# A change to a kernel

A Trainium2 kernel in raw Bass for eight cores. Each change is traced through the code before it is run; then its result is given, and at the end why.

## The inputs

From the reference program:

~~~python
kernel_name = 'mk_prb_d1_jaxref_1024_f3efc2'
def setup_inputs(seed: int = 0):
    np.random.seed(seed)
    _w = jnp.asarray
    def _L0_attn_setup():
        import jax, jax.numpy as jnp
        import numpy as np
        NUM_HEADS = 16
        DIM = 1024
        HARMONICS = 32
        B, L = (2, 2048)
        def holo_linear(x, basis, phase, amp):
            resonance = jnp.einsum('bli,hi->blh', x, basis)
            w = amp * jnp.cos(phase)
            return jnp.einsum('blh,oh->blo', resonance, w)
        key = jax.random.key(seed)
        ks = jax.random.split(key, 13)
        two_pi = 2.0 * np.pi
        def make_proj(k0, k1):
            basis = jax.random.normal(k0, (HARMONICS, DIM), dtype=jnp.float32)
            basis = basis / jnp.linalg.norm(basis, axis=1, keepdims=True)
            phase = jax.random.normal(k1, (DIM, HARMONICS), dtype=jnp.float32) * two_pi
            amp = jnp.ones((DIM, HARMONICS), dtype=jnp.float32) / HARMONICS
            return (basis, phase, amp)
        x = jax.random.normal(ks[0], (B, L, DIM), dtype=jnp.float32)
        bq, pq, aq = make_proj(ks[1], ks[2])
        bk, pk, ak = make_proj(ks[3], ks[4])
        bv, pv, av = make_proj(ks[5], ks[6])
        bo, po, ao = make_proj(ks[7], ks[8])
        return {'x': x, 'basis_q': bq, 'phase_q': pq, 'amp_q': aq, 'basis_k': bk, 'phase_k': pk, 'amp_k': ak, 'basis_v': bv, 'phase_v': pv, 'amp_v': av, 'basis_o': bo, 'phase_o': po, 'amp_o': ao}
    _L0_attn_in = _L0_attn_setup()
    def _L0_ffn_setup():
        import jax, jax.numpy as jnp
        import numpy as np
        B, S, D = (1, 2048, 1024)
        E, K, F = (8, 2, 1408)
        NS = 2
        SCALE = 2.5
        def _swiglu_mlp(x, wg, wu, wd):
            return jax.nn.silu(x @ wg) * (x @ wu) @ wd
        key = jax.random.key(seed)
        ks = jax.random.split(key, 8)
        s = 0.02
        return {'hidden_states': jax.random.normal(ks[0], (B, S, D), jnp.float32), 'gate_w': jax.random.normal(ks[1], (E, D), jnp.float32) * s, 'w_gate': jax.random.normal(ks[2], (E, D, F), jnp.float32) * s, 'w_up': jax.random.normal(ks[3], (E, D, F), jnp.float32) * s, 'w_down': jax.random.normal(ks[4], (E, F, D), jnp.float32) * s, 'sw_gate': jax.random.normal(ks[5], (D, F * NS), jnp.float32) * s, 'sw_up': jax.random.normal(ks[6], (D, F * NS), jnp.float32) * s, 'sw_down': jax.random.normal(ks[7], (F * NS, D), jnp.float32) * s}
    _L0_ffn_in = _L0_ffn_setup()
    _d = {
        "L0_attn_x": _L0_attn_in["x"],
        "L0_attn_basis_q": _L0_attn_in["basis_q"],
        "L0_attn_phase_q": _L0_attn_in["phase_q"],
        "L0_attn_amp_q": _L0_attn_in["amp_q"],
        "L0_attn_basis_k": _L0_attn_in["basis_k"],
        "L0_attn_phase_k": _L0_attn_in["phase_k"],
        "L0_attn_amp_k": _L0_attn_in["amp_k"],
        "L0_attn_basis_v": _L0_attn_in["basis_v"],
        "L0_attn_phase_v": _L0_attn_in["phase_v"],
        "L0_attn_amp_v": _L0_attn_in["amp_v"],
        "L0_attn_basis_o": _L0_attn_in["basis_o"],
        "L0_attn_phase_o": _L0_attn_in["phase_o"],
        "L0_attn_amp_o": _L0_attn_in["amp_o"],
        "L0_ffn_gate_w": _L0_ffn_in["gate_w"],
        "L0_ffn_w_gate": _L0_ffn_in["w_gate"],
        "L0_ffn_w_up": _L0_ffn_in["w_up"],
        "L0_ffn_w_down": _L0_ffn_in["w_down"],
        "L0_ffn_sw_gate": _L0_ffn_in["sw_gate"],
        "L0_ffn_sw_up": _L0_ffn_in["sw_up"],
        "L0_ffn_sw_down": _L0_ffn_in["sw_down"],
    }
    _x0 = _d["L0_attn_x"]
    _d["L0_attn_x"] = jax.random.normal(jax.random.fold_in(jax.random.key(seed), 1), (8, 2048, 1024), dtype=_x0.dtype)
    del _x0
    return _d
~~~

## The kernel

This version passes the check below. Parts that the changes do not touch are left out, as marked.

~~~python
import numpy as np
from contextlib import ExitStack
import concourse.bass as bass
import concourse.mybir as mybir
from concourse.bass_utils import run_bass_kernel_spmd
F32 = mybir.dt.float32
BF16 = mybir.dt.bfloat16
I32 = mybir.dt.int32
AF = mybir.ActivationFunctionType
ALU = mybir.AluOpType
AX = mybir.AxisListType.X
T = 2048
D = 1024
NC8 = 8
NT = 16
NTG = 4
NHEAD = 16
HARM = 32
E = 8
NFM = 11
NMOE = E * NFM
NFS = 22
NHID = NMOE + NFS
GSZ = 4
BIG = 100.0
EPS_LN = 1e-5
TWO_PI = 6.283185307179586
HALF_PI = 1.5707963267948966
INV_2PI = 1.0 / TWO_PI
PI_LO = 3.1415925
FBLK = ((0, 512), (512, 512), (1024, 384))
MT = NT
NEAR = 5
WPIECES = ((0, 1), (2, 3), (4,), (5,))
NG = NHEAD // 4
STEPS = [(qb, g, kc, pr) for qb in range(NTG) for g in range(NG)
         for kc in range(NT) for pr in range(2)]
NSTEP = len(STEPS)
NUNIT = NFS * NTG
FILL0, FILL1 = 2, 500
RK_UNIT = 4
WDA = 8
def blocks_done(s):
    return max(0, min(4 * NUNIT, (s + 1 - FILL0) * 4 * NUNIT // (FILL1 - FILL0)))
def step_of(q):
    return min(s for s in range(NSTEP) if blocks_done(s) > q)
def units_at(s, part):
    return [q // 4 for q in range(blocks_done(s - 1), blocks_done(s)) if q % 4 == part]
C_BQ, C_BK, C_BV, C_BO, C_GW, C_PH, C_AM, NPAR = 0, 256, 512, 768, 1024, 1088, 2112, 3136
SEM_NAMES = (
    "g_iota", "d_par", "v_self", "v_const", "v_cwred", "a_sin", "v_params", "v_w",
    "t_m", "v_m", "dx0", "dx1", "dx2", "dx3", "v_bn", "a_sd", "v_nb", "a_xn", "v_xnh", "g_xnl",
    "dxn0", "dxn1",
    "t_th", "t_tl", "a_fm", "a_xl", "t_g8", "v_lg", "t_k", "v_k", "t_rq", "a_rq",
    "t_qp", "a_qp", "v_cm", "t_cm", "v_mval", "t_bb", "v_bias",
    "v_sub", "a_exps", "v_comb", "v_mask", "t_rk", "v_rk", "v_addr", "v_nt", "d_ls", "d_list", "v_idx",
    "t_st", "a_exp", "t_pv", "v_pv", "v_rn", "t_ro", "a_ro",
    "dws0", "dws1", "dwd", "t_xg", "a_th", "v_h", "t_xu", "v_gl",
    "dxa", "dxb", "t_dn", "v_o", "doa", "dob",
# ... lines 60 to 63 left out
def build_nc():
    nc = bass.Bass("TRN2", target_bir_lowering=False)
    x_h = nc.dram_tensor("x", [T, D], F32, kind="ExternalInput")
    par_h = nc.dram_tensor("par", [128, NPAR], F32, kind="ExternalInput")
    w_gate_h = nc.dram_tensor("w_gate", [E, D, 1408], F32, kind="ExternalInput")
    w_up_h = nc.dram_tensor("w_up", [E, D, 1408], F32, kind="ExternalInput")
    w_down_h = nc.dram_tensor("w_down", [E, 1408, D], F32, kind="ExternalInput")
    sw_gate_h = nc.dram_tensor("sw_gate", [D, 2816], F32, kind="ExternalInput")
    sw_up_h = nc.dram_tensor("sw_up", [D, 2816], F32, kind="ExternalInput")
    sw_down_h = nc.dram_tensor("sw_down", [2816, D], F32, kind="ExternalInput")
    out_h = nc.dram_tensor("out", [T, D], F32, kind="ExternalOutput")
    xn_d = nc.dram_tensor("xn_d", [T, D], BF16, kind="Internal")
    list_d = nc.dram_tensor("list_d", [128 * 128, 2], F32, kind="Internal")
    def sb(name, shape, dtype, stack, side=None):
        if side is None:
            return stack.enter_context(nc.sbuf_tensor(name, shape, dtype))
        return stack.enter_context(nc.sbuf_tensor(name, shape, dtype, side=side))
    def pt(name, shape, dtype, stack):
        return stack.enter_context(nc.psum_tensor(name, shape, dtype))
# ... lines 83 to 87 left out
    bias128 = sb("bias128", [128, 1], F32, so)
    triu = sb("triu", [128, 128], BF16, so)
    ones_sq = sb("ones_sq", [128, 128], BF16, so)
# ... lines 91 to 148 left out
    st1p = ExitStack()
    p_th = [pt(f"p_th{b}", [128, 1024], BF16, st1p) for b in range(2)]
    p_tl = [pt(f"p_tl{b}", [128, 1024], BF16, st1p) for b in range(2)]
    p_q = [pt(f"p_q{b}", [128, 512], F32, st1p) for b in range(2)]
    p_g8 = [pt(f"p_g8{b}", [128, 512], F32, st1p) for b in range(2)]
    st1p.close()
    st1.close()
# ... lines 156 to 159 left out
    xnh_fm = sb("xnh_fm", [128, NC8 * T], BF16, st_x)
    st_x.close()
    wd_b = sb("wd_b", [128, (NFS - WDA) * D], BF16, st_g)
    sb("wd_rest", [128, NC8 * T - (NFS - WDA) * D], BF16, st_g)
    st_w = ExitStack()
    ws_g = [sb(f"ws_g{b}", [128, NC8 * 256], BF16, st_w) for b in range(2)]
    ws_u = [sb(f"ws_u{b}", [128, NC8 * 256], BF16, st_w) for b in range(2)]
    st_a = ExitStack()
    qp = sb("qp", [128, NG * T], BF16, st_a)
    resk4 = sb("resk4", [128, T], BF16, st_a)
    resv = sb("resv", [128, NT * HARM], BF16, st_a)
    gt4 = sb("gt4", [128, NG * 128], BF16, st_a)
    p_sb = [sb(f"p_sb{b}", [128, 1024], BF16, st_a) for b in range(4)]
    r_sb = sb("r_sb", [128, 512], F32, st_a)
    z_sb = sb("z_sb", [128, 512], F32, st_a)
    rz = sb("rz", [128, 512], F32, st_a)
    th = [sb(f"th{b}", [128, 512], F32, st_a) for b in range(2)]
    hg = [sb(f"hg{b}", [128, 512], F32, st_a) for b in range(2)]
    st2p = ExitStack()
    p_s = [pt(f"p_s{b}", [128, 1024], F32, st2p) for b in range(2)]
    p_pv = [pt(f"p_pv{b}", [128, 512], F32, st2p) for b in range(2)]
    p_f = [pt(f"p_f{b}", [128, 512], F32, st2p) for b in range(2)]
    st2p.close()
    st_a.close()
    st_w.close()
    st4 = ExitStack()
    x4 = [sb(f"x4_{b}", [128, D], F32, st4) for b in range(2)]
    o4 = [sb(f"o4_{b}", [128, D], F32, st4) for b in range(2)]
    st4p = ExitStack()
    p_o = [pt(f"p_o{b}", [128, 1024], F32, st4p) for b in range(2)]
    st4p.close()
    st4.close()
# ... lines 192 to 217 left out
    def v3(th):
        return th.ap().rearrange("p (i e) -> p i e", e=8)
    def b3(th16):
        return bass.AP(th16, 0, [[16, 128], [1, 16], [0, 8]])
    def fm(th, c, tg):
        return th[:, c * T + tg * 512: c * T + tg * 512 + 512]
    def expert_tiles(eng, e, count, tile, rest):
        def at(mark):
            return f"{eng.engine.name}_e{e}_{mark}"
# ... lines 227 to 255 left out
    def far_tail(eng, far):
        done = f"{eng.engine.name}_end"
        eng.br(done)
        for far_tiles in far:
            far_tiles()
        nc.switch_bb(done)
    def tile_counts(eng):
        regs = [eng.alloc_register(f"nt{e}_{eng.engine.name}") for e in range(E)]
        for e in range(E):
            eng.reg_load(regs[e], ntile[0:1, e:e + 1])
        return regs
    def slot_col(th, e, t, w=1):
        return th[:, (e * MT + t) * w:(e * MT + t + 1) * w]
    def weight_piece(e, j):
        b = e % 2
        if j < 4:
            dst, src = (weg[b], w_gate_h) if j < 2 else (weu[b], w_up_h)
            c0 = (j % 2) * 4
            return (dst.ap()[:, c0 * 1408:(c0 + 4) * 1408].rearrange("p (c f) -> p c f", c=4),
                    src[e, c0 * 128:(c0 + 4) * 128, :].rearrange("(c p) f -> p c f", p=128))
        f0, f1 = (0, 6) if j == 4 else (6, NFM)
        return (wed[b].ap()[:, f0 * D:f1 * D].rearrange("p (c f) -> p c f", c=f1 - f0),
                w_down_h[e, f0 * 128:f1 * 128, :].rearrange("(c p) f -> p c f", p=128))
    def wd_chunk(f):
        return (wd_a, f * D) if f < WDA else (wd_b, (f - WDA) * D)
    def tensor_program(te, S):
# ... lines 282 to 315 left out
        def project_k(tg):
            if tg >= 1:
                te.wait_ge(S["a_qp"], 4 * tg - 1)
            for c in range(NC8):
                mm = te.matmul(p_q[0][:, :], bask4[:, c * 128:(c + 1) * 128], fm(xnh_fm, c, tg),
                               start=(c == 0), stop=(c == NC8 - 1))
            mm.then_inc(S["t_k"], 1)
# ... lines 323 to 338 left out
        for i in range(NT):
# ... lines 340 to 354 left out
            if i >= 1:
                logits_and_v(i - 1)
            if i >= 4 and i % 4 == 0:
                project_k(i // 4 - 1)
            if i == 6:
                head_matrices()
            if i >= 7 and i % 4 == 3:
                project_q((i - 7) // 4)
        logits_and_v(NT - 1)
        project_k(NTG - 1)
        project_q(NTG - 1)
        te.wait_ge(S["v_cm"], 1)
        te.wait_ge(S["v_lg"], NT)
        for k in range(2):
            mm = te.transpose(p_g8[0][0:1, k * 128:(k + 1) * 128], cm2[:, k:k + 1], ident_f[:])
        mm.then_inc(S["t_cm"], 1)
        te.wait_ge(S["v_mval"], 1)
        te.matmul(p_g8[0][:, 256:257], onesrow[:], mval[:],
                  start=True, stop=True).then_inc(S["t_bb"], 1)
        te.wait_ge(S["v_bias"], 1)
        te.wait_ge(S["a_qp"], NG * NTG)
        def scores(s):
            qb, g, kc, pr = STEPS[s]
            if s >= 2:
                te.wait_ge(S["a_exp"], s - 1)
            for j in range(2):
                r0 = 32 * (2 * pr + j)
                mm = te.matmul(p_s[pr][:, j * 512:(j + 1) * 512],
                               resk4[r0:r0 + 32, kc * 128:(kc + 1) * 128],
                               qp[r0:r0 + 32, g * T + qb * 512:g * T + qb * 512 + 512],
                               start=True, stop=True)
            mm.then_inc(S["t_st"], 1)
        def weighted_values(s):
            qb, g, kc, pr = STEPS[s]
            te.wait_ge(S["a_exp"], s + 1)
            if kc == 0 and s >= 32:
                te.wait_ge(S["v_pv"], 4 * (s // 32 - 1) + 2 * pr + 2)
            for j in range(2):
                q = 64 * pr + 32 * j
                te.matmul(p_pv[pr][q:q + 32, :], resv[:, kc * HARM:(kc + 1) * HARM],
                          p_sb[s % 4][:, j * 512:(j + 1) * 512],
                          start=(kc == 0), stop=(kc == NT - 1))
            for j in range(2):
                q = 64 - 64 * pr + 32 * j
                mm = te.matmul(p_pv[pr][q:q + 32, :], ones_sq[:, 0:32],
                               p_sb[s % 4][:, j * 512:(j + 1) * 512],
                               start=(kc == 0), stop=(kc == NT - 1))
            mm.then_inc(S["t_pv"], 1)
        def gate_up_block(q):
            m, part = q // 4, q % 4
            f, tg = m // NTG, m % NTG
            b, f0 = (f // 2) % 2, (f % 2) * 128
            if part == 0:
                if m % 8 == 0:
                    te.wait_ge(S[f"dws{b}"], 32 * (f // 4 + 1))
                if m >= 1:
                    te.wait_ge(S["v_h"], m)
                if m == RK_UNIT:
                    te.wait_ge(S["v_mask"], 1)
                    te.matmul(p_f[0][:, 0:128], triu[:], msk[:], start=True, stop=False)
                    te.matmul(p_f[0][:, 0:128], ones_sq[:], cum2[:, 0:128],
                              start=False, stop=True)
                    te.matmul(p_f[0][:, 128:136], ones_sq[:], cum2[:, 128:136],
                              start=True, stop=True).then_inc(S["t_rk"], 1)
                    te.wait_ge(S["v_rk"], 1)
            elif part == 2 and m >= 1:
                te.wait_ge(S["v_gl"], m)
            ws = ws_g if part < 2 else ws_u
            for c in range(4 * (part % 2), 4 * (part % 2) + 4):
                mm = te.matmul(p_f[part // 2][:, :],
                               ws[b][:, c * 256 + f0:c * 256 + f0 + 128], fm(xnh_fm, c, tg),
                               start=(c == 0), stop=(c == NC8 - 1))
            if part == 1:
                mm.then_inc(S["t_xg"], 1)
            elif part == 3:
                mm.then_inc(S["t_xu"], 1)
        for s in range(NSTEP + 2):
            if s < NSTEP:
                scores(s)
            if s >= 2:
                weighted_values(s - 2)
            for q in range(blocks_done(s - 1), blocks_done(s)):
                gate_up_block(q)
        for tg in range(NTG):
            if tg == 0:
                te.wait_ge(S["v_pv"], 4 * NTG * NG)
            else:
                te.wait_ge(S["a_ro"], tg)
            te.wait_ge(S["v_rn"], NG * (tg + 1))
            for g in range(NG):
                mm = te.matmul(p_pv[0][:, :], gt4[:, g * 128:(g + 1) * 128],
                               qp[:, g * T + tg * 512:g * T + tg * 512 + 512],
                               start=(g == 0), stop=(g == NG - 1))
            mm.then_inc(S["t_ro"], 1)
        te.wait_ge(S["dwd"], 16)
        for i in range(NT):
            if i >= 2:
                te.wait_ge(S["v_o"], i - 1)
            for f in range(NFS):
                if i == 0 and f == WDA:
                    te.wait_ge(S["dwd"], 48)
                wd, off = wd_chunk(f)
                for half in range(2):
                    te.matmul(p_o[i % 2][:, half * 512:half * 512 + 512],
                              g_all[:, (i * NFS + f) * 128:(i * NFS + f + 1) * 128],
                              wd[:, off + half * 512:off + half * 512 + 512],
                              start=(f == 0), stop=False)
            if i % 4 == 0:
                te.wait_ge(S["a_ro"], i // 4 + 1)
            for half in range(2):
                mm = te.matmul(p_o[i % 2][:, half * 512:half * 512 + 512],
                               reso4[:, i * 128:(i + 1) * 128],
                               w_bd[:, half * 512:half * 512 + 512], start=False, stop=True)
            mm.then_inc(S["t_dn"], 1)
        counts = tile_counts(te)
        te.wait_ge(S["v_o"], NT)
        def x_transposes(bank, src, done):
            for c in range(NC8):
                mm = te.transpose(bank[:, c * 128:(c + 1) * 128], src[:, c * 128:(c + 1) * 128],
                                  ident_bf[:])
            mm.then_inc(done, 1)
# ... lines 476 to 478 left out
        for e in range(E):
            b = e % 2
            k0 = e * MT
            def tile(t, e=e, k0=k0, b=b):
# ... lines 483 to 490 left out
                def gate_up(blk):
                    n = 3 * k + blk
                    f0, fn = FBLK[blk]
                    if n >= 2:
                        te.wait_ge(S["a_si"], max(n - 1, 3 * k0))
                    for c in range(NC8):
                        mm = te.matmul(p_g[n % 2][:, 0:fn], xT[:, c * 128:(c + 1) * 128],
# ... lines 498 to 500 left out
                    if n >= 2:
                        te.wait_ge(S["v_g"], max(n - 1, 3 * k0))
                    if t == 0 and blk == 0:
                        te.wait_ge(S[f"dwu{b}"], 32 * (e // 2 + 1))
# ... lines 505 to 508 left out
                    mm.then_inc(S["t_u"], 1)
                def g_transposes(blk, bank):
                    te.wait_ge(S["v_g"], 3 * k + blk + 1)
                    f0, fn = FBLK[blk]
                    for q in range(fn // 128):
                        mm = te.transpose(bank[:, q * 128:(q + 1) * 128],
                                          g_tm[k % 2][:, f0 + q * 128:f0 + (q + 1) * 128],
                                          ident_bf[:])
                    mm.then_inc(S["t_gt"], 1)
                def down(lo, hi):
                    for f in range(lo, hi):
                        for half in range(2):
                            mm = te.matmul(p_y[half][:, :], gT[k % 2][:, f * 128:(f + 1) * 128],
                                           wed[b][:, f * D + half * 512:f * D + half * 512 + 512],
                                           start=(f == 0), stop=(f == NFM - 1))
                            if f == NFM - 1:
                                mm.then_inc(S["t_y"], 1)
# ... lines 526 to 529 left out
                if t >= 1:
                    te.wait_ge(S["a_x0"], min(e + 2, E))
                g_transposes(0, p_gt)
                gate_up(2)
# ... lines 534 to 558 left out
            def rest(n, e=e, k0=k0):
                te.wait_ge(S["t_y"], 2 * (k0 + n))
                if n < MT:
                    te.sem_inc(S["t_g"], 3 * (MT - n))
                    te.sem_inc(S["t_u"], 3 * (MT - n))
                    te.sem_inc(S["t_gt"], 3 * (MT - n))
                    te.sem_inc(S["t_y"], 2 * (MT - n))
                if n < MT - 1:
                    te.sem_inc(S["t_x1"], MT - 1 - n)
            far.append(expert_tiles(te, e, counts[e], tile, rest))
        far_tail(te, far)
    def vector_program(v, S):
        own = 0
        def chain(inst):
            nonlocal own
            own += 1
            inst.then_inc(S["v_self"], 1)
# ... lines 576 to 580 left out
        v.tensor_single_scalar(triu[:], iota2d[:], 0.0, ALU.is_gt)
        v.memset(ones_sq[:], 1.0).then_inc(S["v_const"], 1)
        def stats(i):
            b = i % 2
            v.wait_ge(S[f"dx{i % 4}"], 16 * (i // 4 + 1))
            chain(v.bn_stats(bst[b][:, 0:6], x_tm[i % 4][:, 0:512]))
            chain(v.bn_stats(bst[b][:, 6:12], x_tm[i % 4][:, 512:1024]))
            v.wait_ge(S["v_self"], own)
            v.bn_aggr(mv[b][:], bst[b][:]).then_inc(S["v_bn"], 1)
        def rstd_nbias(i):
            b = i % 2
            v.wait_ge(S["a_sd"], i + 1)
            if i >= 2:
                v.wait_ge(S["a_xn"], i - 1)
            chain(v.reciprocal(rstd[b][:], std[b][:]))
            v.wait_ge(S["v_self"], own)
            v.tensor_scalar(nbias[b][:], mv[b][:, 0:1], rstd[b][:], -1.0, ALU.mult,
                            ALU.mult).then_inc(S["v_nb"], 1)
        P = par[:, C_PH:C_PH + 1024]
        def cos_turns():
            v.wait_ge(S["d_par"], 16)
            chain(v.tensor_scalar(cw_t[:], P, HALF_PI, INV_2PI, ALU.add, ALU.mult))
            v.wait_ge(S["v_self"], own)
            chain(v.tensor_copy(cw_k[:], cw_t[:]))
            v.wait_ge(S["v_self"], own)
            chain(v.tensor_copy(cw_f[:], cw_k[:]))
            chain(v.tensor_single_scalar(cw_t[:], P, HALF_PI, ALU.add))
        def cos_reduce():
            v.wait_ge(S["v_self"], own)
            chain(v.scalar_tensor_tensor(cw_t[:], cw_f[:], -TWO_PI, cw_t[:], ALU.mult, ALU.add))
            v.wait_ge(S["v_self"], own)
            chain(v.tensor_single_scalar(cw_f[:], cw_t[:], PI_LO, ALU.is_gt))
            v.wait_ge(S["v_self"], own)
            chain(v.scalar_tensor_tensor(cw_t[:], cw_f[:], -TWO_PI, cw_t[:], ALU.mult, ALU.add))
        def cos_clamp():
            v.wait_ge(S["v_self"], own)
            chain(v.tensor_single_scalar(cw_f[:], cw_t[:], -PI_LO, ALU.is_lt))
            v.wait_ge(S["v_self"], own)
            chain(v.scalar_tensor_tensor(cw_t[:], cw_f[:], TWO_PI, cw_t[:], ALU.mult, ALU.add))
            v.wait_ge(S["v_self"], own)
            v.tensor_scalar(cw_t[:], cw_t[:], PI_LO, -PI_LO, ALU.min,
                            ALU.max).then_inc(S["v_cwred"], 1)
        def cos_weights():
            v.wait_ge(S["a_sin"], 1)
            v.tensor_tensor(w_bf[:], cw_f[:], par[:, C_AM:C_AM + 1024],
                            ALU.mult).then_inc(S["v_w"], 1)
        def col(c0, n):
            return par[:, c0:c0 + NC8 * n].rearrange("p (c h) -> p c h", c=NC8)
        rhs_v = rhs48.ap().rearrange("p (c h) -> p c h", c=NC8)
        def bases():
# ... lines 631 to 641 left out
            v.tensor_copy(rhs_v[:, :, 8:16],
                          gwd.ap().rearrange("p (c h) -> p c h", c=NC8)).then_inc(S["v_params"], 1)
        def matrices_out():
            v.wait_ge(S["t_m"], 2)
            v.tensor_copy(w_am[:], p_q[0][0:32, :]).then_inc(S["v_m"], 1)
            v.tensor_copy(gt4[:], p_q[1][:, :]).then_inc(S["v_m"], 1)
        def logits_out(i):
            v.wait_ge(S["t_g8"], i + 1)
            v.tensor_reduce(lg_all[:, i * 8:(i + 1) * 8],
                            bass.AP(p_g8[i % 2], 0, [[512, 128], [1, 8], [8, 2]]), AX, ALU.add)
            v.tensor_copy(resv[:, i * HARM:(i + 1) * HARM],
                          p_g8[i % 2][:, 16:48]).then_inc(S["v_lg"], 1)
        def keys_out(tg):
            v.wait_ge(S["t_k"], tg + 1)
            v.tensor_copy(resk4[:, tg * 512:(tg + 1) * 512], p_q[0][:, :]).then_inc(S["v_k"], 1)
            v.wait_ge(S["v_k"], tg + 1)
            chain(v.tensor_reduce(colmax[:, 16 + tg:17 + tg], resk4[:, tg * 512:(tg + 1) * 512],
                                  AX, ALU.max, apply_absolute_value=True))
        def query_max(tg):
            for g in range(NG):
                v.wait_ge(S["a_qp"], 4 * tg + g + 1)
                chain(v.tensor_reduce(colmax[:, 4 * tg + g:4 * tg + g + 1],
                                      qp[:, g * T + tg * 512:g * T + tg * 512 + 512],
                                      AX, ALU.max, apply_absolute_value=True))
# ... lines 666 to 704 left out
        chain(v.tensor_reduce(cm2[:, 0:1], colmax[:, 0:16], AX, ALU.max))
        v.tensor_reduce(cm2[:, 1:2], colmax[:, 16:20], AX, ALU.max).then_inc(S["v_cm"], 1)
        v.wait_ge(S["t_cm"], 1)
        chain(v.tensor_reduce(mrow[:, 0:2], p_g8[0][0:1, 0:256].rearrange("p (k t) -> p k t", k=2),
# ... lines 709 to 719 left out
        def route_shift():
            v.wait_ge(S["v_lg"], NT)
            chain(v.tensor_reduce(m16[:], v3(lg_all), AX, ALU.max))
            v.wait_ge(S["v_self"], own)
            v.tensor_tensor(v3(s_all), v3(lg_all), b3(m16), ALU.subtract).then_inc(S["v_sub"], 1)
# ... lines 725 to 762 left out
        def route_counts():
            chain(v.memset(cum2[:, 0:8], 0.0))
            v.wait_ge(S["v_self"], own)
            chain(v.tensor_copy(cum[:, 8:136], msk[:]))
            chain(v.tensor_copy(cum2[:, 8:16], msk[:, 0:8]))
            v.wait_ge(S["v_self"], own)
            chain(v.tensor_tensor(cum2[:, 16:136], cum[:, 16:136], cum[:, 8:128], ALU.add))
            v.wait_ge(S["v_self"], own)
            chain(v.tensor_copy(cum[:, 8:24], cum2[:, 8:24]))
            chain(v.tensor_tensor(cum[:, 24:136], cum2[:, 24:136], cum2[:, 8:120], ALU.add))
            v.wait_ge(S["v_self"], own)
            chain(v.tensor_copy(cum2[:, 8:40], cum[:, 8:40]))
            chain(v.tensor_tensor(cum2[:, 40:136], cum[:, 40:136], cum[:, 8:104], ALU.add))
            v.wait_ge(S["v_self"], own)
            chain(v.tensor_copy(cum[:, 8:72], cum2[:, 8:72]))
            chain(v.tensor_tensor(cum[:, 72:136], cum2[:, 72:136], cum2[:, 8:72], ALU.add))
            v.wait_ge(S["v_self"], own)
            v.tensor_copy(cum2[:, 8:136], cum[:, 8:136]).then_inc(S["v_mask"], 1)
        def route_weights():
            v.wait_ge(S["v_self"], own)
            chain(v.tensor_tensor(rw16[:], m16[:], m2_16[:], ALU.add))
            v.wait_ge(S["v_self"], own)
            chain(v.tensor_single_scalar(rw16[:], rw16[:], 1e-20, ALU.add))
            v.wait_ge(S["v_self"], own)
            chain(v.reciprocal(rw16[:], rw16[:]))
            v.wait_ge(S["v_self"], own)
            chain(v.tensor_single_scalar(rw16[:], rw16[:], 2.5, ALU.mult))
            chain(v.tensor_tensor(v3(mk1), v3(mk1), b3(m16), ALU.mult))
            chain(v.tensor_tensor(v3(mk2), v3(mk2), b3(m2_16), ALU.mult))
            v.wait_ge(S["v_self"], own)
            chain(v.tensor_tensor(comb_all[:], mk1[:], mk2[:], ALU.add))
            v.wait_ge(S["v_self"], own)
            v.tensor_tensor(slot_ent.ap().rearrange("p (i e w) -> p i e w", e=8, w=2)[:, :, :, 1],
                            v3(comb_all), b3(rw16), ALU.mult).then_inc(S["v_comb"], 1)
        def route_ranks():
            v.wait_ge(S["t_rk"], 1)
            chain(v.tensor_copy(nrow[:], p_f[0][:, 128:136]))
            v.tensor_copy(rank[:], p_f[0][:, 0:128]).then_inc(S["v_rk"], 1)
            v.wait_ge(S["v_rk"], 1)
        def route_slots():
            v.wait_ge(S["v_self"], own)
            v.wait_ge(S["g_iota"], 4)
            chain(v.tensor_tensor(spos[:], tokid[:], rank[:], ALU.subtract))
            chain(v.tensor_single_scalar(nrow_i[:], nrow[:], 127.0, ALU.add))
            v.wait_ge(S["v_self"], own)
            chain(v.tensor_tensor(v3(spos), v3(spos),
                                  bass.AP(nrow, 0, [[8, 128], [0, 16], [1, 8]]), ALU.add))
            chain(v.tensor_single_scalar(nrow_i[:], nrow_i[:], 7, ALU.arith_shift_right))
            v.wait_ge(S["v_self"], own)
            chain(v.tensor_tensor(rank[:], rank[:], spos[:], ALU.subtract))
            v.tensor_single_scalar(ntile[:], nrow_i[:], 1, ALU.max).then_inc(S["v_nt"], 1)
            v.wait_ge(S["v_self"], own)
            chain(v.tensor_tensor(rank[:], rank[:], msk[:], ALU.mult))
            v.wait_ge(S["v_self"], own)
            chain(v.tensor_tensor(spos_i[:], spos[:], rank[:], ALU.add))
            v.wait_ge(S["v_self"], own)
            chain(v.tensor_single_scalar(stile[:], spos_i[:], 7, ALU.arith_shift_right))
            chain(v.tensor_scalar(slot_addr[:], spos_i[:], 127, 7, ALU.bitwise_and,
                                  ALU.logical_shift_left))
            v.wait_ge(S["v_self"], own)
            chain(v.tensor_copy(rank[:], slot_addr[:]))
            chain(v.tensor_copy(spos[:], stile[:]))
            v.wait_ge(S["v_self"], own)
            chain(v.tensor_tensor(rank[:], rank[:], spos[:], ALU.add))
            v.wait_ge(S["v_self"], own)
            chain(v.tensor_tensor(slot_addr[:], rank[:], eoff[:], ALU.add))
            v.tensor_copy(slot_ent.ap().rearrange("p (i w) -> p i w", w=2)[:, :, 0],
                          tokid[:]).then_inc(S["v_addr"], 1)
        def swish(m):
            b = m % 2
            v.wait_ge(S["a_th"], m + 1)
            if m >= 2:
                v.wait_ge(S["v_gl"], m - 1)
            v.scalar_tensor_tensor(hg[b][:], th[b][:], 1.0, p_f[0][:, :], ALU.add,
                                   ALU.mult).then_inc(S["v_h"], 1)
        def swiglu(m):
            b, f, tg = m % 2, m // NTG, m % NTG
            v.wait_ge(S["t_xu"], m + 1)
            v.wait_ge(S["v_h"], m + 1)
            v.scalar_tensor_tensor(
                bass.AP(g_all, (4 * tg * NFS + f) * 128, [[NFS * T, 128], [NFS * 128, 4], [1, 128]]),
                hg[b].ap().rearrange("p (i t) -> p i t", i=4), 0.5,
                p_f[1].ap().rearrange("p (i t) -> p i t", i=4), ALU.mult,
                ALU.mult).then_inc(S["v_gl"], 1)
        def take_pair(n, pr):
            r0 = 64 * pr
            v.wait_ge(S["t_pv"], 32 * n + 31 + pr)
            if n >= 1:
                v.wait_ge(S["v_rn"], n)
            v.tensor_copy(r_sb[r0:r0 + 64, :], p_pv[pr][r0:r0 + 64, :]).then_inc(S["v_pv"], 1)
            v.tensor_copy(z_sb[r0:r0 + 64, :],
                          p_pv[pr][64 - r0:128 - r0, :]).then_inc(S["v_pv"], 1)
        def invert(n, part):
            v.wait_ge(S["v_pv"], 4 * n + 4)
            if n >= 1:
                v.wait_ge(S["v_rn"], n)
            chain(v.reciprocal(rz[:, part * 128:part * 128 + 128],
                               z_sb[:, part * 128:part * 128 + 128]))
        def normalise(n):
            qb, g = n // NG, n % NG
            v.wait_ge(S["v_self"], own)
            v.wait_ge(S["t_pv"], 32 * n + 32)
            v.tensor_tensor(qp[:, g * T + qb * 512:g * T + qb * 512 + 512], r_sb[:], rz[:],
                            ALU.mult).then_inc(S["v_rn"], 1)
        v.wait_ge(S["dxn0"], 128)
        v.wait_ge(S["dxn1"], 128)
        for s in range(NSTEP + 8):
            n, k = (s - 32) // 32, (s - 32) % 32
            if n >= 0:
                if k < 2:
                    take_pair(n, k)
                elif k < 6:
                    invert(n, k - 2)
                elif k == 6:
                    normalise(n)
            if s == 0:
                route_shift()
            elif s == 2:
                route_first()
            elif s == 6:
                route_second()
            elif s == 10:
                route_counts()
            elif s == 14:
                route_weights()
            if s < NSTEP:
                for m in units_at(s, 1):
                    swish(m)
                for m in units_at(s, 3):
                    swiglu(m)
            if s == step_of(4 * RK_UNIT):
                route_ranks()
            elif s == step_of(4 * RK_UNIT) + 4:
                route_slots()
        v.wait_ge(S["d_list"], 16)
        v.tensor_copy(tok_idx[:], list_sb.ap().rearrange("p (i w) -> p i w", w=2)[:, :, 0]
                      ).then_inc(S["v_idx"], 1)
        for i in range(NT):
            b = i % 2
            v.wait_ge(S["dxa"] if b == 0 else S["dxb"], 16 * (i // 2 + 1))
            if i >= 2:
                v.wait_ge(S["doa"] if b == 0 else S["dob"], 16 * (i // 2))
            v.wait_ge(S["t_dn"], i + 1)
            v.tensor_tensor(o4[b][:], x4[b][:], p_o[b][:, :], ALU.add).then_inc(S["v_o"], 1)
        counts = tile_counts(v)
        far = []
        for e in range(E):
            k0 = e * MT
            def tile(t, e=e, k0=k0):
                k = k0 + t
                def glu(blk):
                    n = 3 * k + blk
                    f0, fn = FBLK[blk]
                    v.wait_ge(S["t_u"], n + 1)
                    v.wait_ge(S["a_si"], n + 1)
                    if blk == 0 and k >= 2:
                        v.wait_ge(S["t_gt"], max(3 * (k - 1), 3 * k0))
                    v.scalar_tensor_tensor(g_tm[k % 2][:, f0:f0 + fn], silu[n % 2][:, 0:fn],
                                           list_sb[:, 2 * k + 1:2 * k + 2],
                                           p_u[n % 2][:, 0:fn],
                                           ALU.mult, ALU.mult).then_inc(S["v_g"], 1)
                def g_copy(blk, bank):
                    f0, fn = FBLK[blk]
                    v.wait_ge(S["t_gt"], 3 * k + blk + 1)
                    if blk == 0 and k >= 2:
                        v.wait_ge(S["t_y"], max(2 * (k - 1), 2 * k0))
                    v.tensor_copy(gT[k % 2][:, f0:f0 + fn], bank[:, 0:fn]).then_inc(S["v_gt"], 1)
                glu(0)
                glu(1)
# ... lines 932 to 941 left out
            def rest(n, e=e, k0=k0):
                v.wait_ge(S["v_y"], k0 + n)
                if n < MT:
                    v.sem_inc(S["v_g"], 3 * (MT - n))
                    v.sem_inc(S["v_gt"], 3 * (MT - n))
                    v.sem_inc(S["v_y"], MT - n)
            far.append(expert_tiles(v, e, counts[e], tile, rest))
        far_tail(v, far)
    def scalar_program(s, S):
        s.dma_start(par[:, :], par_h[:, :]).then_inc(S["d_par"], 16)
        s.wait_ge(S["v_const"], 1)
        def evict(i):
            b = i % 2
            s.wait_ge(S["t_th"], i + 1)
            s.activation(xnh_fm.ap().rearrange("p (c t) -> p c t", c=NC8)
                         [:, :, i * 128:(i + 1) * 128],
                         p_th[b].ap().rearrange("p (c t) -> p c t", c=NC8),
                         AF.Copy).then_inc(S["a_fm"], 1)
            s.wait_ge(S["t_tl"], i + 1)
            if i >= 2:
                s.wait_ge(S["t_g8"], i - 1)
            s.activation(xnl_t[b][:], p_tl[b][:, :], AF.Copy).then_inc(S["a_xl"], 1)
        def queries_out(tg):
            s.wait_ge(S["t_rq"], tg + 1)
            if tg >= 2:
                s.wait_ge(S["t_qp"], 4 * (tg - 1))
            s.activation(resq[tg % 2][:], p_q[1][0:HARM, :], AF.Copy).then_inc(S["a_rq"], 1)
            for g in range(NG):
                s.wait_ge(S["t_qp"], 4 * tg + g + 1)
                s.activation(qp[:, g * T + tg * 512:g * T + tg * 512 + 512], p_q[g % 2][:, :],
                             AF.Copy).then_inc(S["a_qp"], 1)
        def std_dev(i):
            s.wait_ge(S["v_bn"], i + 1)
            if i >= 2:
                s.wait_ge(S["v_nb"], i - 1)
            s.activation(std[i % 2][:], mv[i % 2][:, 1:2], AF.Sqrt,
                         bias=epsln[:]).then_inc(S["a_sd"], 1)
        std_dev(0)
        for i in range(NT):
            b = i % 2
            s.wait_ge(S["v_nb"], i + 1)
            if i >= 2:
                s.wait_ge(S["g_xnl"], i - 1)
            s.activation(xn_f[b][:], x_tm[i % 4][:], AF.Identity, scale=rstd[b][:],
                         bias=nbias[b][:]).then_inc(S["a_xn"], 1)
            if i + 1 < NT:
                std_dev(i + 1)
            if i >= 1:
                evict(i - 1)
            if i == 4:
                s.wait_ge(S["v_cwred"], 1)
                s.activation(cw_f[:], cw_t[:], AF.Sin, scale=-1.0).then_inc(S["a_sin"], 1)
            if i >= 8 and i % 4 == 0:
                queries_out((i - 8) // 4)
        evict(NT - 1)
        queries_out(NTG - 2)
        queries_out(NTG - 1)
        s.wait_ge(S["v_bias"], 1)
        for k in range(NSTEP):
            s.wait_ge(S["t_st"], k + 1)
            if k >= 4:
                s.wait_ge(S["t_pv"], k - 3)
            s.activation(p_sb[k % 4][:], p_s[k % 2][:, :], AF.Exp,
                         scale=0.125, bias=bias128[:]).then_inc(S["a_exp"], 1)
            if k == 1:
                s.wait_ge(S["v_sub"], 1)
                s.activation(s_all[:], s_all[:], AF.Exp).then_inc(S["a_exps"], 1)
            for m in units_at(k, 1):
                s.wait_ge(S["t_xg"], m + 1)
                if m >= 2:
                    s.wait_ge(S["v_h"], m - 1)
                s.activation(th[m % 2][:], p_f[0][:, :], AF.Tanh,
                             scale=0.5).then_inc(S["a_th"], 1)
        for tg in range(NTG):
            s.wait_ge(S["t_ro"], tg + 1)
            s.activation(reso4[:, tg * 512: tg * 512 + 512], p_pv[0][:, :],
                         AF.Copy).then_inc(S["a_ro"], 1)
        s.wait_ge(S["v_nt"], 1)
        counts = tile_counts(s)
        s.wait_ge(S["v_o"], NT)
        s.wait_ge(S["t_x0"], 1)
        s.activation(xgT0[0][:], p_gt[:, :], AF.Copy).then_inc(S["a_x0"], 1)
        far = []
        for e in range(E):
            k0 = e * MT
            def tile(t, e=e, k0=k0):
                k = k0 + t
                for blk, (f0, fn) in enumerate(FBLK):
                    n = 3 * k + blk
                    s.wait_ge(S["t_g"], n + 1)
                    if n >= 2:
                        s.wait_ge(S["v_g"], max(n - 1, 3 * k0))
                    s.activation(silu[n % 2][:, 0:fn], p_g[n % 2][:, 0:fn],
                                 AF.Silu).then_inc(S["a_si"], 1)
# ... lines 1036 to 1049 left out
            def rest(n, e=e, k0=k0):
                s.wait_ge(S["a_y"], k0 + n)
                if n < MT:
                    s.sem_inc(S["a_si"], 3 * (MT - n))
                    s.sem_inc(S["a_y"], MT - n)
                if n < MT - 1:
                    s.sem_inc(S["a_x1"], MT - 1 - n)
            far.append(expert_tiles(s, e, counts[e], tile, rest))
        far_tail(s, far)
    def gpsimd_program(g, S):
# ... lines 1060 to 1067 left out
        def load_pair(p):
            b = p % 2
            for ws, src in ((ws_g[b], sw_gate_h), (ws_u[b], sw_up_h)):
                g.dma_start(ws.ap().rearrange("p (c f) -> p c f", c=NC8),
                            src[:, p * 256:(p + 1) * 256].rearrange("(c p) f -> p c f", p=128)
                            ).then_inc(S[f"dws{b}"], 16)
        def load_down(dst, f0, f1):
            g.dma_start(dst.rearrange("p (c f) -> p c f", c=f1 - f0),
                        sw_down_h[f0 * 128:f1 * 128, :].rearrange("(c p) f -> p c f", p=128)
                        ).then_inc(S["dwd"], 16)
        def scatter_slots(j0, j1):
            for j in range(j0, j1):
                g.indirect_dma_start(list_d[:, :],
                                     bass.IndirectOffsetOnAxis(ap=slot_addr[:, j:j + 1], axis=0),
                                     slot_ent[:, 2 * j:2 * j + 2], None).then_inc(S["d_ls"], 16)
# ... lines 1083 to 1098 left out
        for p in range(2, NFS // 2):
            g.wait_ge(S["t_xu"], 8 * (p - 1))
            load_pair(p)
            if p < 5:
                scatter_slots(32 * (p - 1), 32 * p)
        g.wait_ge(S["t_xu"], NUNIT)
        load_down(wd_b[:, 0:7 * D], WDA, WDA + 7)
        load_down(wd_b[:, 7 * D:14 * D], WDA + 7, NFS)
        def load_piece(e, j):
            dst, src = weight_piece(e, j)
            g.dma_start(dst, src).then_inc(S[f"dw{'gguudd'[2 * (j // 2)]}{e % 2}"], 16)
        def gather(dst, e, t, done):
            g.indirect_dma_start(dst[:, :], None, xn_d[:, :],
                                 bass.IndirectOffsetOnAxis(ap=slot_col(tok_idx, e, t), axis=0)
                                 ).then_inc(S[done], 16)
        g.wait_ge(S["v_rn"], NTG * NG)
        g.wait_ge(S["t_ro"], NTG)
        for j in range(4):
            load_piece(0, j)
# ... lines 1118 to 1128 left out
        counts = tile_counts(g)
        g.wait_ge(S["v_o"], NT)
        g.wait_ge(S["doa"], 128)
        g.wait_ge(S["dob"], 128)
        far = []
        for e in range(E):
            k0 = e * MT
            def load_next(t, e=e):
                if e + 1 < E:
                    for j in WPIECES[t]:
                        load_piece(e + 1, j)
            def tile(t, e=e, k0=k0, load_next=load_next):
# ... lines 1141 to 1147 left out
                if 1 <= t and t + 2 < MT:
                    g.wait_ge(S["t_x1"], 15 * e + (t if t >= 3 else 0))
                    gather(xgr[t % 2], e, t + 2, f"d_gr{t % 2}_{e}")
                if t == 0 and e >= 1:
# ... lines 1152 to 1177 left out
    def sync_program(sy, S):
# ... lines 1179 to 1189 left out
        sy.dma_start(list_sb[:, :], list_d.ap().rearrange("(p r) w -> p (r w)", p=128)
                     ).then_inc(S["d_list"], 16)
        sy.wait_ge(S["t_xu"], NUNIT)
        for i in range(2):
            sy.dma_start(x4[i][:, :], x_h[i * 128:(i + 1) * 128, :]
                         ).then_inc(S["dxa"] if i == 0 else S["dxb"], 16)
        for i in range(NT):
            b = i % 2
            sy.wait_ge(S["v_o"], i + 1)
            if i + 2 < NT:
                sy.dma_start(x4[b][:, :], x_h[(i + 2) * 128:(i + 3) * 128, :]
                             ).then_inc(S["dxa"] if b == 0 else S["dxb"], 16)
            sy.dma_start(out_h[i * 128:(i + 1) * 128, :], o4[b][:, :]
                         ).then_inc(S["doa"] if b == 0 else S["dob"], 16)
        sy.wait_ge(S["doa"], 16 * (NT // 2))
        sy.wait_ge(S["dob"], 16 * (NT // 2))
    with ExitStack() as st_sem:
        S = {nm: st_sem.enter_context(nc.semaphore(nm)) for nm in SEM_NAMES}
# ... lines 1208 to 1214 left out
_NC_CACHE = None
def kernel(**inputs):
    global _NC_CACHE
    if _NC_CACHE is None:
        _NC_CACHE = build_nc()
# ... lines 1220 to 1229 left out
    def f32(name):
        return np.asarray(inputs["L0_attn_" + name], dtype=np.float32)
    def chunked(a, n):
        return a.reshape(NC8, 128, n).transpose(1, 0, 2).reshape(128, NC8 * n)
    def quarters(a):
        return a.reshape(4, 256, HARM).transpose(0, 2, 1).reshape(128, 256)
# ... lines 1236 to 1249 left out
~~~

## The check

Each version is built for the chip and then run in the instruction-level simulator with its race detector on. The run must end, and the outputs must be finite and agree with the reference within bounds. A version can fail by a data race, a semaphore race, a deadlock, NaN or inf, wrong values, a read of memory that it has not written, or a refusal by the build. The simulator fills memory that was never written with NaN and refuses most reads of bytes that still belong to an earlier tile.

## Change 1, to the kernel above

~~~diff
--- before.py
+++ after.py
@@ -33,15 +33,18 @@
 NEAR = 5
 WPIECES = ((0, 1), (2, 3), (4,), (5,))
 NG = NHEAD // 4
-STEPS = [(qb, g, kc, pr) for qb in range(NTG) for g in range(NG)
-         for kc in range(NT) for pr in range(2)]
-NSTEP = len(STEPS)
+KEYS = [(qb, g, kc) for qb in range(NTG) for g in range(NG) for kc in range(NT)]
+NKEY = len(KEYS)
+NSTEP = 2 * NKEY
 NUNIT = NFS * NTG
-FILL0, FILL1 = 2, 500
+FILL0, FILL1 = 1, 250
 RK_UNIT = 4
 WDA = 8
 def blocks_done(s):
-    return max(0, min(4 * NUNIT, (s + 1 - FILL0) * 4 * NUNIT // (FILL1 - FILL0)))
+    def after(k):
+        return max(0, min(4 * NUNIT, (k + 1 - FILL0) * 4 * NUNIT // (FILL1 - FILL0)))
+    k = s // 2
+    return after(k) if s % 2 else min(after(k), after(k - 1) + 1)
 def step_of(q):
     return min(s for s in range(NSTEP) if blocks_done(s) > q)
 def units_at(s, part):
@@ -169,14 +172,14 @@
     resk4 = sb("resk4", [128, T], BF16, st_a)
     resv = sb("resv", [128, NT * HARM], BF16, st_a)
     gt4 = sb("gt4", [128, NG * 128], BF16, st_a)
-    p_sb = [sb(f"p_sb{b}", [128, 1024], BF16, st_a) for b in range(4)]
+    p_sb = [sb(f"p_sb{b}", [128, 2048], BF16, st_a) for b in range(2)]
     r_sb = sb("r_sb", [128, 512], F32, st_a)
     z_sb = sb("z_sb", [128, 512], F32, st_a)
     rz = sb("rz", [128, 512], F32, st_a)
     th = [sb(f"th{b}", [128, 512], F32, st_a) for b in range(2)]
     hg = [sb(f"hg{b}", [128, 512], F32, st_a) for b in range(2)]
     st2p = ExitStack()
-    p_s = [pt(f"p_s{b}", [128, 1024], F32, st2p) for b in range(2)]
+    p_s = pt("p_s", [128, 2048], F32, st2p)
     p_pv = [pt(f"p_pv{b}", [128, 512], F32, st2p) for b in range(2)]
     p_f = [pt(f"p_f{b}", [128, 512], F32, st2p) for b in range(2)]
     st2p.close()
@@ -374,31 +377,29 @@
         te.wait_ge(S["v_bias"], 1)
         te.wait_ge(S["a_qp"], NG * NTG)
         def scores(s):
-            qb, g, kc, pr = STEPS[s]
+            qb, g, kc = KEYS[s // 2]
+            half = s % 2
             if s >= 2:
                 te.wait_ge(S["a_exp"], s - 1)
-            for j in range(2):
-                r0 = 32 * (2 * pr + j)
-                mm = te.matmul(p_s[pr][:, j * 512:(j + 1) * 512],
+            for j in range(4):
+                r0 = 32 * j
+                q0 = g * T + qb * 512 + half * 256
+                mm = te.matmul(p_s[:, j * 512 + half * 256:j * 512 + half * 256 + 256],
                                resk4[r0:r0 + 32, kc * 128:(kc + 1) * 128],
-                               qp[r0:r0 + 32, g * T + qb * 512:g * T + qb * 512 + 512],
+                               qp[r0:r0 + 32, q0:q0 + 256],
                                start=True, stop=True)
             mm.then_inc(S["t_st"], 1)
-        def weighted_values(s):
-            qb, g, kc, pr = STEPS[s]
-            te.wait_ge(S["a_exp"], s + 1)
-            if kc == 0 and s >= 32:
-                te.wait_ge(S["v_pv"], 4 * (s // 32 - 1) + 2 * pr + 2)
-            for j in range(2):
-                q = 64 * pr + 32 * j
-                te.matmul(p_pv[pr][q:q + 32, :], resv[:, kc * HARM:(kc + 1) * HARM],
-                          p_sb[s % 4][:, j * 512:(j + 1) * 512],
-                          start=(kc == 0), stop=(kc == NT - 1))
-            for j in range(2):
-                q = 64 - 64 * pr + 32 * j
-                mm = te.matmul(p_pv[pr][q:q + 32, :], ones_sq[:, 0:32],
-                               p_sb[s % 4][:, j * 512:(j + 1) * 512],
-                               start=(kc == 0), stop=(kc == NT - 1))
+        def weighted_values(k):
+            kc = KEYS[k][2]
+            te.wait_ge(S["a_exp"], 2 * k + 2)
+            if kc == 0 and k >= NT:
+                te.wait_ge(S["v_pv"], 2 * (k // NT))
+            for bank, lhs in ((p_pv[0], resv[:, kc * HARM:(kc + 1) * HARM]),
+                              (p_pv[1], ones_sq[:, 0:32])):
+                for j in range(4):
+                    mm = te.matmul(bank[32 * j:32 * j + 32, :], lhs,
+                                   p_sb[k % 2][:, j * 512:(j + 1) * 512],
+                                   start=(kc == 0), stop=(kc == NT - 1))
             mm.then_inc(S["t_pv"], 1)
         def gate_up_block(q):
             m, part = q // 4, q % 4
@@ -431,13 +432,13 @@
         for s in range(NSTEP + 2):
             if s < NSTEP:
                 scores(s)
-            if s >= 2:
-                weighted_values(s - 2)
+            if s % 2 == 1 and s >= 3:
+                weighted_values((s - 3) // 2)
             for q in range(blocks_done(s - 1), blocks_done(s)):
                 gate_up_block(q)
         for tg in range(NTG):
             if tg == 0:
-                te.wait_ge(S["v_pv"], 4 * NTG * NG)
+                te.wait_ge(S["v_pv"], 2 * NTG * NG)
             else:
                 te.wait_ge(S["a_ro"], tg)
             te.wait_ge(S["v_rn"], NG * (tg + 1))
@@ -844,16 +845,14 @@
                 hg[b].ap().rearrange("p (i t) -> p i t", i=4), 0.5,
                 p_f[1].ap().rearrange("p (i t) -> p i t", i=4), ALU.mult,
                 ALU.mult).then_inc(S["v_gl"], 1)
-        def take_pair(n, pr):
-            r0 = 64 * pr
-            v.wait_ge(S["t_pv"], 32 * n + 31 + pr)
+        def take_group(n):
+            v.wait_ge(S["t_pv"], NT * (n + 1))
             if n >= 1:
                 v.wait_ge(S["v_rn"], n)
-            v.tensor_copy(r_sb[r0:r0 + 64, :], p_pv[pr][r0:r0 + 64, :]).then_inc(S["v_pv"], 1)
-            v.tensor_copy(z_sb[r0:r0 + 64, :],
-                          p_pv[pr][64 - r0:128 - r0, :]).then_inc(S["v_pv"], 1)
+            v.tensor_copy(r_sb[:], p_pv[0][:, :]).then_inc(S["v_pv"], 1)
+            v.tensor_copy(z_sb[:], p_pv[1][:, :]).then_inc(S["v_pv"], 1)
         def invert(n, part):
-            v.wait_ge(S["v_pv"], 4 * n + 4)
+            v.wait_ge(S["v_pv"], 2 * n + 2)
             if n >= 1:
                 v.wait_ge(S["v_rn"], n)
             chain(v.reciprocal(rz[:, part * 128:part * 128 + 128],
@@ -861,7 +860,7 @@
         def normalise(n):
             qb, g = n // NG, n % NG
             v.wait_ge(S["v_self"], own)
-            v.wait_ge(S["t_pv"], 32 * n + 32)
+            v.wait_ge(S["t_pv"], NT * (n + 1))
             v.tensor_tensor(qp[:, g * T + qb * 512:g * T + qb * 512 + 512], r_sb[:], rz[:],
                             ALU.mult).then_inc(S["v_rn"], 1)
         v.wait_ge(S["dxn0"], 128)
@@ -869,9 +868,9 @@
         for s in range(NSTEP + 8):
             n, k = (s - 32) // 32, (s - 32) % 32
             if n >= 0:
-                if k < 2:
-                    take_pair(n, k)
-                elif k < 6:
+                if k == 1:
+                    take_group(n)
+                elif 2 <= k < 6:
                     invert(n, k - 2)
                 elif k == 6:
                     normalise(n)
@@ -1000,9 +999,12 @@
         for k in range(NSTEP):
             s.wait_ge(S["t_st"], k + 1)
             if k >= 4:
-                s.wait_ge(S["t_pv"], k - 3)
-            s.activation(p_sb[k % 4][:], p_s[k % 2][:, :], AF.Exp,
-                         scale=0.125, bias=bias128[:]).then_inc(S["a_exp"], 1)
+                s.wait_ge(S["t_pv"], k // 2 - 1)
+            q0 = (k % 2) * 256
+            s.activation(p_sb[(k // 2) % 2].ap().rearrange("p (j t) -> p j t", j=4)
+                         [:, :, q0:q0 + 256],
+                         p_s.ap().rearrange("p (j t) -> p j t", j=4)[:, :, q0:q0 + 256],
+                         AF.Exp, scale=0.125, bias=bias128[:]).then_inc(S["a_exp"], 1)
             if k == 1:
                 s.wait_ge(S["v_sub"], 1)
                 s.activation(s_all[:], s_all[:], AF.Exp).then_inc(S["a_exps"], 1)
~~~

### Trace

1. The hunks, in order.
 - `STEPS` becomes `KEYS`, with `NKEY` = 4·4·16 = 256 and `NSTEP` = 512. `FILL0, FILL1 = 1, 250`, and `blocks_done` works per key.
 - `p_sb` goes from four [128,1024] to two [128,2048] BF16. `p_s` goes from two [128,1024] to one [128,2048] F32, four banks.
 - `scores(s)` has four row tiles. Each writes 256 columns of its own bank, and the half is `s % 2`. Semaphores are `a_exp` and `t_st`.
 - `weighted_values(k)` runs once per key. Values go to `p_pv[0]` and sums to `p_pv[1]`. Semaphores are `a_exp`, `v_pv`, `t_pv`.
 - The tensor loop calls it at odd s ≥ 3, and the final wait is `v_pv` ≥ 32.
 - `take_group`, `invert` and `normalise` get new counts on `t_pv` and `v_pv`, and the vector schedule changes.
 - The scalar exp reads a strided half of `p_s`, writes a strided half of `p_sb`, and waits `t_pv` ≥ `k // 2 - 1`.

2. Is `blocks_done` monotone and complete? `after(k)` = k·352//249. At s=-1, k=-1 and the result is 0. s=0 and s=1 give 0, s=2 gives min(1, 0+1) = 1, s=3 gives 1. A key adds 1 or 2 blocks; the even step takes one and the odd step the rest. At k=249 `after` is 352, so all 4·88 blocks are issued by s=499, below 512. `step_of(16)`: after(12)=16 and after(13)=18, so s=26 gives 17. Block 16 is issued at s=26, where the vector engine runs `route_ranks`; block 17's `swish(4)` comes at s=27, after it. `v_mask` is set at vector step 10. The routing order survives.

3. Space. `p_sb` held 4·2048 B = 8192 B per partition and now holds 2·4096 B, the same. PSUM is 8 KiB + 4 KiB + 4 KiB = 16 KiB, exactly eight banks. `p_s` takes banks 0-3, where `p_th` and `p_tl` lay. Their evictions precede `a_qp` = 16 in the scalar queue, and the tensor engine waits `a_qp`, `NG * NTG`. The new `p_sb[0]` covers the old 0 and 1 and is written by k=0,1; `p_sb[1]` covers the old 2 and 3 and is written by k=2,3. The `v_sub` wait after k=1 therefore still stands before the same bytes.

4. Are the matmuls legal? Each score has K=32 at partitions 0/32/64/96 and a 256-column output at j·512 + half·256, inside bank j. Row tile j always writes bank j, so different row tiles never share a bank here. In `weighted_values`, K is 128 and four column tiles write quadrants 0-3 of one bank. `start` at kc=0 clears bits per bank × quadrant, so the four groups do not clear each other. In `scores`, `start=True` clears bits of the whole bank × quadrants but not data, and each score is a single matmul, so the other half keeps its values.

5. Reuse of `p_sb`. exp(k) for key K=k//2 overwrites key K-2 and needs K-1 finished keys; `s.wait_ge(S["t_pv"], k // 2 - 1)` is that number. For k=4 it is 1, for k=511 it is 254. The reader waits `te.wait_ge(S["a_exp"], 2 * k + 2)`, both halves. No overlap of bytes.

6. Can the loop deadlock? At tensor s=5: scores(5) needs `a_exp` 4, then weighted(1) needs `a_exp` 4. exp(4) needs `t_pv` 1, given by weighted(0) at s=3. At s=35, weighted(16) needs `v_pv` 2; `take_group(0)` runs at vector s=33 and needs `t_pv` 16, from weighted(15) at tensor s=33, before that step's gate blocks. Vector steps up to 32 need only blocks issued by 32. Last trip: s=513 issues weighted(255), `t_pv` reaches 256, and `take_group(15)` waits 16·16 = 256 at vector s=513, inside the range to 519. `normalise(15)` falls at s=518. `v_pv` ends at 32 = `2 * NTG * NG`. Every wait is reachable.

7. Group output. Values of head j lie in `p_pv[0][32j:32j+32]` and sums in the same rows of `p_pv[1]`, matching `r_sb` and `z_sb`. `normalise(n)` overwrites the `qp` block of group n after `t_pv` 16(n+1); all its scores precede that. `take_group` holds both copies behind `v_rn` ≥ n, and `invert` waits `v_pv` ≥ 2n+2. The next group's first write waits `v_pv` 2(k//16), so no read of `p_pv` overlaps it.

8. Which accesses may run together on `p_s`? Before, even steps used `p_s[0]` (banks 0-1) and odd steps `p_s[1]` (banks 2-3), so the lag of one step put the two engines in different banks. Now `te.wait_ge(S["a_exp"], s - 1)` before `scores(s)` guarantees only exps 0..s-2. Take s=2: the wait is `a_exp` ≥ 1, so exp(0) is done. scores(2) writes columns 0-255, 512-767, 1024-1279 and 1536-1791, in banks 0, 1, 2, 3. exp(1) waits only `t_st` ≥ 2 (`k >= 4` is not yet true) and reads columns 256-511, 768-1023, 1280-1535 and 1792-2047, in the same four banks and on all 128 partitions. The bytes are disjoint; the banks are not.

9. Does any other wait separate them? Before scores(2), the tensor queue has scores(1) and no weighted call (`s >= 3` fails). blocks_done(1) is 0, so no gate block stands there either. Nothing waits for `a_exp` ≥ 2. In the middle, s=100: scores(100) waits `a_exp` 99, while exp(99) waits `t_st` 100 and `t_pv` 48, both met before scores(100). weighted(48) at s=99 waits only `a_exp` 98 and `v_pv` 6. The same pair is open on nearly every step. Even s=1 against exp(0) is open: scores(1) has no `a_exp` wait, while exp(0) starts at `t_st` 1.

10. Is disjointness of columns enough? The Trainium skill's PSUM page says no: a TensorE write and a ScalarE read in one bank × 32-partition quadrant at the same time raise `PSUM_COLLISION`, disjoint columns included, and readers mostly get wrong data. Its rule is to guard by bank × quadrant. Each row tile's output spans 128 partitions here, so every quadrant of each bank is shared.

11. Remaining places: the final `p_pv[0]` projection waits `v_pv` 32 and `v_rn`, and `p_o` in banks 0-3 comes after all exps. The left-out parts (`gate_up`, `project_q`, `rest` and others) are not needed for this finding.

12. Weighing. Counts, space and byte-level hazards all close. The open fault is scores(s) writing banks 0-3 while exp(s-1) reads their other halves, first possible at s=1 and repeated through the attention loop. The forecast is a PSUM bank conflict, met before any value could be compared. The remaining doubt is whether the check judges conflicts by bank or only by overlapping bytes.

Verdict before the run: it fails with a data race (chance of passing: 17 in 100).

### Result

The version failed with a data race.

~~~text
PsumBankConflict: PSUM bank conflict (core 0): Activation READ(p_s) and the earlier PE WRITE(p_s) both use PSUM bank 0, partitions 0-31, and nothing orders them: the earlier instruction is PE instruction #632 and engine Activation is only synchronized with PE instructions through #631.
Prior Instruction I-815 :  PE Matmult out=[dt.float32@p_s_set+256:[[2048, 128], [1, 256]]] in=[dt.bfloat16@qp_set+256:[[8192, 32], [1, 256]], dt.bfloat16@resk4_set:[[2048, 32], [1, 128]]] start_tensor_calc=True stop_tensor_calc=True tile_size=(32, 128) tile_position=(0, 0) 
Current Instruction I-27770 : ACT Activation out=[dt.bfloat16@p_sb0_set:[[2048, 128], [512, 4], [1, 256]]] in=[dt.float32@p_s_set:[[2048, 128], [512, 4], [1, 256]], dt.float32@bias128_set:[[1, 128], [1, 1]], 0.125, 0] func=ActivationFunctionType.Exp  update:S[a_exp]++1
~~~

## Trying a fix

Steps 8 and 9 found it. I-815, PE #632, is `scores(1)` at `p_s` column 256; I-27770 is `exp(0)`, synchronized only through #631. `scores(s)` must wait for `exp(s-1)`, from s=1. That keeps the halves and one bank per row tile; packing a half into two banks would not.

~~~diff
--- before.py
+++ after.py
@@ -380,6 +380,6 @@
             qb, g, kc = KEYS[s // 2]
             half = s % 2
-            if s >= 2:
-                te.wait_ge(S["a_exp"], s - 1)
+            if s >= 1:
+                te.wait_ge(S["a_exp"], s)
             for j in range(4):
                 r0 = 32 * j
~~~

With `a_exp` at s, every earlier read of `p_s` is finished before `scores(s)` writes, and `t_st` orders the next read behind it. The stricter wait might deadlock, but `exp(s-1)` needs only `t_st` s and, from s=5, `t_pv` (s-1)//2-1, both signalled by earlier tensor steps. Each tanh follows its own exp. Space and counts stay unchanged. A second fault in the new group schedule or left-out lines remains possible but looks less likely. Chance of passing: 85 in 100.

The patched version passed the check.

The run passed, which confirms that an exp-to-scores order closes the reported conflict and that the stricter wait neither deadlocks nor spoils the values; the patched version was not run on a chip. The patch cures the fault. It gives up the overlap of `scores(s)` with `exp(s-1)`. No other printed place needs mending.

## Why change 1 failed

The rule goes by bank and 32-partition quadrant, not by bytes. The Trainium skill's PSUM page measured a TensorE write against a ScalarE read at disjoint columns: `PSUM_COLLISION` and mostly wrong data for the reader. A chip is harmed too wherever the accesses coincide (this kernel on a chip: not run). Before the change, consecutive steps used different tensors of two banks each, so a wait that lagged by one step was enough.

The trace in hindsight. Step 8 decided it: it set the `a_exp` wait of `s - 1` beside the four banks that both halves now share. Step 9 named the pair that failed, and step 10 supplied the bank rule. Recounted: after(12) = 16 and after(13) = 18; `take_group(15)` falls at s=513; exp(99) needs `t_pv` 48. In step 2, "A key adds 1 or 2 blocks" is wrong at the ends: key 0 and keys 250 to 255 add none, which changes nothing in the finding. The first run settles the doubt left in step 12: the check judges by bank, not by overlapping bytes. It stopped at the first exp, so the counts, group schedule and values of steps 2 to 7 were tested only by the patched version, which passed with one wait made stricter. Step 3 placed `p_s` in banks 0-3 partly past left-out allocations; the message confirms bank 0.

To carry over. When a PSUM double buffer split by bank becomes one split by columns inside shared banks, recheck every wait with a lag of one step: each TensorE write must be ordered against the ScalarE read of any column in the same bank and quadrant.
